# A change to a kernel

A Trainium2 kernel in raw Bass. Each change is traced through the code before it is run; then its result is given, and at the end why.

## The inputs

From the reference program:

~~~python
kernel_name = 'mk_conv_preact_d2_conv_nchw256_718ce3'
~~~

The reference program's inputs, by name, type and shape:

~~~text
x: float32 [4, 256, 64, 64]
L0_conv_w_off: float32 [27, 256, 3, 3]
L0_conv_b_off: float32 [27]
L0_conv_w_conv: float32 [256, 256, 3, 3]
L1_conv_w1: float32 [256, 256, 3, 3]
L1_conv_gamma1: float32 [256]
L1_conv_beta1: float32 [256]
L1_conv_w2: float32 [256, 256, 3, 3]
L1_conv_gamma2: float32 [256]
L1_conv_beta2: float32 [256]
~~~

## The kernel

This version passes the check below. Parts that the changes do not touch are left out, as marked.

~~~python
def build(nc, x, w_off, b_off, w_conv, w1, w2, bn_params, ident, group_avg, sel_hl, base, out):
    import concourse.bass as bass
    from concourse import mybir
    from contextlib import ExitStack
    F32, F32R, BF16, I32 = mybir.dt.float32, mybir.dt.float32r, mybir.dt.bfloat16, mybir.dt.int32
    ALU, ACT, AX = mybir.AluOpType, mybir.ActivationFunctionType, mybir.AxisListType
    ds = bass.ds
    NB, C, H, W = 4, 256, 64, 64
    CT = C // 128
    TAPS = 9
    RC = 8
    PX = RC * W
    NR = H // RC
    NCH = NB * NR
    PT = PX // 128
    NG = TAPS * PT
    RING = 12
    QP = 65
    NW = CT * TAPS * C
    EPS = 1e-5
    tbl = [nc.dram_tensor(f"quads{b}", (QP, QP, 4, C), F32).ap() for b in range(NB)]
    x1_d = nc.dram_tensor("x1", (NB, C, H, W), F32).ap()
    h1_d = nc.dram_tensor("h1", (NB, C, H, W), F32).ap()
    def rows_of(t, b, r0, n):
        v = t.rearrange("b (t c) h w -> b c t h w", c=128)
        return v[ds(b, 1), :, :, ds(r0, n), :].rearrange("b c t h w -> (b c) t (h w)")
    def flat(ap):
        return ap.rearrange("p t h w -> p t (h w)")
# ... lines 29 to 32 left out
    def need(eng, s, v):
        if not isinstance(v, int) or v > 0:
            eng.wait_ge(s, v)
    s_held = sem("held")
    def hold(eng, s, v):
        if isinstance(v, int) and v <= 0:
            return
        eng.wait_ge(s, v)
        eng.sem_inc(s_held, 1)
# ... lines 42 to 45 left out
    with outer, names:
# ... lines 47 to 50 left out
        class Chunk:
            def __init__(self, b, r, r_half, p, first, last):
                self.b, self.r, self.p, self.first, self.last = b, r, p, first, last
                self.n, self.half = b * NR + r, b * (NR // 2) + r_half
# ... lines 55 to 68 stand in the diff
            ST = sb(one, "ST", [128, 3, CT, PX])
            wconv = sb(one, "wconv", [128, CT, TAPS, C])
            woff = sb(one, "woff", [128, CT, TAPS, 64], F32R)
            xo = sb(one, "xo", [128, 2, CT, 10, W])
            xf = sb(one, "xf", [128, 2, CT, 10, W])
            po = sb(one, "po", [128, 2, 2, CT, 10, W + 2], F32R)
            pf = sb(one, "pf", [128, 2, 2, CT, 10, W + 2], F32R)
            yT = sb(one, "yT", [128, PT, C])
            om_c = sb(one, "om_c", [64, PX])
            om = sb(one, "om", [128, PT, 27])
            base_s = sb(one, "base_s", [128, NR, PT * 18])
            pos = sb(one, "pos", [128, 3, PT * 18])
            posi = sb(one, "posi", [128, PT * 18], I32)
            mk = sb(one, "mk", [128, 3, PT * TAPS])
            quad = sb(one, "quad", [128, NR, NG], I32)
            wts = sb(one, "wts", [128, NR, 4 * NG])
# ... lines 85 to 89 left out
            idn = sb(one, "idn", [128, 128])
            gavg = sb(one, "gavg", [128, 128])
# ... lines 92 to 95 left out
            st0 = sb(one, "st0", [128, CT, NR, 6])
            st1 = sb(one, "st1", [128, CT, NR, 6])
            mv = sb(one, "mv", [128, CT, 2])
            gm = sb(one, "gm", [128, CT, 2])
            gsq = sb(one, "gsq", [128, CT])
            sc0 = sb(one, "sc0", [128, CT])
            bi0 = sb(one, "bi0", [128, CT])
            sc1 = sb(one, "sc1", [128, CT])
            bi1 = sb(one, "bi1", [128, CT])
# ... lines 105 to 108 left out
            psX = ps(one, "psX", [128, 512])
            psT = ps(one, "psT", [128, CT, PX])
# ... lines 111 to 117 stand in the diff
            raw_off = ST[:, 0, :, :].rearrange("p t x -> p (t x)")[:, 0:CT * TAPS * 27].rearrange(
                "p (t k j) -> p t k j", t=CT, k=TAPS)
            zero_sb = xf[:, 0, :, :, :].rearrange("p t h w -> p (t h w)")[:, 0:2 * C]
# ... lines 121 to 123 left out
            z_stat = sem("z_stats_done")
# ... lines 125 to 127 left out
            s_gnst, s_gnmm, s_gnv, s_gnsq, s_gnok = sem("gn_moments"), sem("gn_group_sums"), sem("gn_var"), sem("gn_sqrt"), sem("gn_ready")
            s_gch, s_gsum = sem("gn_step"), sem("gn_aggregated")
            CREDIT = 2
            o_load = [sem(f"o_x_loaded{i}") for i in range(2)]
            o_y, o_hi, o_split, o_conv = sem("o_y_ready"), sem("o_hi_ready"), sem("o_split_ready"), sem("o_conv_done")
            o_tr, o_yt, o_tw = sem("o_y_transposed"), sem("o_yT_ready"), sem("o_table_written")
# ... lines 134 to 137 left out
            d_xl = [sem(f"d_xres_loaded{i}") for i in range(2)]
            d_x1, d_stat, d_store = sem("d_x1_ready"), sem("d_stats_done"), sem("d_x1_stored")
# ... lines 140 to 152 stand in the diff
            @block.sync
            def _(sp):
                for dst, src in ((idn[:], ident), (gavg[:], group_avg), (selhl[:], sel_hl),
# ... lines 156 to 158 left out
                    sp.dma_start(dst, src).then_inc(s_const, 16)
                sp.wait_ge(s_zero, 2)
                sp.dma_start(boff[0:27, :], b_off.rearrange("(a o) -> a o", o=1)).then_inc(s_const, 16)
                sp.sem_inc(f_store, CREDIT)
                sp.wait_ge(z_stat, CREDIT)
                def load_z(z):
                    hold(sp, z_stat, z.n - 1 + CREDIT)
                    sp.dma_start(xz[:, z.p], rows_of(x, z.b, z.r * RC, RC)).then_inc(z_load[z.p], 16)
                def one_time_loads():
                    sp.dma_start(stage, w1.rearrange("(t c) k o -> c t (k o)", c=128)).then_inc(s_wraw, 16)
                    sp.dma_start(wconv[:].rearrange("p t k o -> p t (k o)"),
                                 w_conv.rearrange("(t c) k o -> c t (k o)", c=128)).then_inc(s_wconv, 16)
                    table_border()
                def table_border():
                    sp.wait_ge(s_zero, 6)
                    rows = [tbl[b][y, :, 2 * q:2 * q + 2, :].rearrange("x q c -> x (q c)") for b in range(NB) for y, q in ((0, 0), (QP - 1, 1))]
                    cols = [tbl[b][:, xx, q, :] for b in range(NB) for xx, q in ((0, 0), (0, 2), (QP - 1, 1), (QP - 1, 3))]
                    for d in rows:
                        sp.dma_start(d, zero_sb[0:QP, 0:d.shape[1]]).then_inc(s_edge, 16)
                    sp.wait_ge(s_edge, 16 * len(rows))
                    for d in cols:
                        sp.dma_start(d, zero_sb[0:QP, 0:d.shape[1]]).then_inc(s_edge, 16)
                def store_x1(b, r, n):
                    hold(sp, d_x1, n + 1 + CREDIT)
                    sp.dma_start(rows_of(x1_d, b, r * RC, RC), x1c[:]).then_inc(d_store, 16)
                def load_f(f):
# ... lines 185 to 205 stand in the diff
                        if s == 1:
                            sp.wait_ge(s_edge, 16 * 6 * NB)
                        store_x1(s - 1, NR - 1, f.n + NR - 1)
                        hold(sp, d_store, 16 * (f.n + NR))
# ... lines 210 to 215 stand in the diff
                            for dy in range(2):
                                for dx in range(2):
                                    dst = tbl[o.b][ds(o.r * RC + h + 1 - dy, PT, step=2), 1 - dx:1 - dx + W, 2 * dy + dx, :]
                                    sp.dma_start(dst.rearrange("t x c -> x t c"),
                                                 yT[64 * h:64 * h + 64, :, :]).then_inc(o_tw, 16)
# ... lines 221 to 227 stand in the diff
            def _(pool):
                pool.memset(ones[:], 1.0).then_inc(s_zero, 1)
                pool.memset(boff[:], 0.0).then_inc(s_zero, 1)
                pool.memset(xf[:], 0.0).then_inc(s_zero, 1)
                pool.memset(po[:].bitcast(F32), 0.0).then_inc(s_zero, 1)
                pool.memset(pf[:].bitcast(F32), 0.0).then_inc(s_zero, 1)
                pool.memset(eps_t[:], EPS).then_inc(s_zero, 1)
                def emit(s, z, o, d, f):
                    if not d:
                        return
                    if d.first:
                        if s == 0:
                            pool.wait_ge(s_tern, 1)
                            pool.wait_ge(s_edge, 16 * 6 * NB)
                        hold(pool, o_tw, 128 * (d.n + NR))
                    hold(pool, o_idx, d.n + 1)
                    hold(pool, d_tr, TAPS * (d.n - 1) + CREDIT)
                    pool.tensor_copy(quad_c[:, d.p, :], quad[:, ds(d.r, 1), :].rearrange("p r i -> p (r i)")).then_inc(d_qpick, 1)
                    hold(pool, d_qpick, d.n + 1)
                    for i in range(NG):
                        if i % PT == RING % PT:
                            hold(pool, d_tr, TAPS * d.n + (i - RING) // PT + 1 + CREDIT)
                        pool.indirect_dma_start(
                            out=G[:, i % RING, :], out_offset=None, in_=tbl[d.b].rearrange("y x q c -> (y x) (q c)"),
                            in_offset=bass.IndirectOffsetOnAxis(ap=quad_c[:, d.p, i:i + 1], axis=0)).then_inc(d_g[i % RING], 16)
                schedule(pool, emit)
            @block.scalar
            def _(act):
# ... lines 256 to 258 left out
                def group_sqrt(norm):
                    act.wait_ge(s_gnv, NORMS.index(norm) + 1)
                    act.activation(gsq[:], gsq[:], ACT.Sqrt, bias=eps_t[:, 0:1]).then_inc(s_gnsq, 1)
                def om_evac(o):
                    act.wait_ge(o_conv, o.n + 1 + CREDIT)
                    act.activation(om_c[:], psA[0:64, :], ACT.Identity, bias=boff[:, 0:1], scale=1.0).then_inc(o_omc, 1)
                def om_turned(o):
                    act.wait_ge(o_om, o.n + 1)
                    need(act, o_idx, o.n)
# ... lines 268 to 277 stand in the diff
                            for t in range(PT):
                                i = PT * k + t
                                act.wait_ge(d_g[i % RING], 16 * (NG // RING * d.n + i // RING + 1))
                                g = G[:, i % RING, 0:C]
# ... lines 282 to 312 stand in the diff
                            act.wait_ge(f_stat, f.n + CREDIT)
# ... lines 314 to 331 stand in the diff
                def step(ins):
                    ins.then_inc(s_init, 1)
                    count[0] += 1
                    dve.wait_ge(s_init, count[0])
                for free in (f_split, o_split, d_x1, d_mac, z_stat, f_stat):
                    dve.sem_inc(free, CREDIT)
                dve.wait_ge(s_const, 112)
                dve.wait_ge(s_zero, 6)
                step(dve.memset(woff[:].bitcast(F32), 0.0))
                step(dve.tensor_copy(woff[:, :, :, 0:27], raw_off))
# ... lines 342 to 348 stand in the diff
                    step(dve.tensor_reduce(wst[:, 2:3], raw, AX.X, ALU.min))
                    dve.tensor_scalar(wst[:, 2:3], wst[:, 2:3], -1.0, None, ALU.mult).then_inc(s_wtr, 1)
                    dve.wait_ge(s_wrd, 2 * m + 1)
                    step(dve.tensor_reduce(wmm[:, 0:1], ps_w_row, AX.X, ALU.max))
                    dve.tensor_scalar(wmm[:, 1:3], idn[0:2, 0:2], wmm[:, 0:1], None, ALU.mult).then_inc(s_wtr, 1)
                    dve.wait_ge(s_wrd, 2 * m + 2)
                    step(dve.tensor_copy(wall[:, 0:3], ps_w[:, 0:3]))
                    step(dve.tensor_scalar(wall[:, 3:4], wall[:, 0:1], 1.0 / (C * C * TAPS), None, ALU.mult))
                    step(dve.tensor_tensor(wall[:, 1:2], wall[:, 1:2], wall[:, 3:4], ALU.subtract))
                    step(dve.scalar_tensor_tensor(wall[:, 2:3], wall[:, 2:3], -1.0, wall[:, 3:4], ALU.mult, ALU.subtract))
                    step(dve.tensor_tensor(wall[:, 4:5], wall[:, 1:2], wall[:, 2:3], ALU.subtract))
# ... lines 360 to 371 stand in the diff
                    ins.then_inc(s_gsum, 1)
                    dve.wait_ge(s_gsum, c + 1)
                    mean, var = mv[:, :, 0], mv[:, :, 1]
# ... lines 375 to 388 stand in the diff
                    dve.scalar_tensor_tensor(bias, gm[:, :, 0], -1.0, scale, ALU.mult, ALU.mult).then_inc(s_gnok, 1)
                def split(c, src, pad, y, hi, done, conv):
                    dve.wait_ge(y, c.n + 1)
                    dve.wait_ge(conv, c.n - 1 + CREDIT)
                    rows = slice(c.top, c.top + c.rows)
                    for t in range(CT):
                        i = dve.tensor_copy(pad[:, c.p, 0, t, rows, 1:W + 1], src[:, c.p, t, rows, :])
                    i.then_inc(hi, 1)
                    if c.first or c.last:
                        edge = 0 if c.first else 9
                        for part in range(2):
                            dve.memset(pad[:, c.p, part, :, edge, 1:W + 1].bitcast(F32), 0.0)
                    dve.wait_ge(hi, c.n + 1)
                    for t in range(CT):
                        i = dve.tensor_tensor(pad[:, c.p, 1, t, rows, 1:W + 1], src[:, c.p, t, rows, :],
                                              pad[:, c.p, 0, t, rows, 1:W + 1].bitcast(F32), ALU.subtract)
                    i.then_inc(done, 1)
                def finish_deform(b, r, n, p, half):
                    dve.wait_ge(d_conv, TAPS * (n + 1))
                    dve.wait_ge(d_xl[p], 16 * (half + 1))
                    need(dve, d_store, 16 * n)
                    dve.tensor_tensor(x1c[:], psD[:], xres[:, p], ALU.add).then_inc(d_x1, 1)
                    need(dve, d_x1, n + 1 + CREDIT)
                    for t in range(CT):
                        i = dve.bn_stats(st1[:, t, ds(r, 1), :].rearrange("p r s -> p (r s)"), x1c[:, t, :])
                    i.then_inc(d_stat, 1)
                def take_stats(z):
                    dve.wait_ge(z_load[z.p], 16 * (z.half + 1))
                    for t in range(CT):
                        i = dve.bn_stats(st0[:, t, ds(z.r, 1), :].rearrange("p r s -> p (r s)"), xz[:, z.p, t, :])
                    i.then_inc(z_stat, 1)
                def indices(o):
# ... lines 421 to 426 left out
                    v3 = lambda a: a.rearrange("p (t i) -> p t i", t=PT)
                    yx = lambda a, m: a.rearrange("p (t k m) -> p k t m", t=PT, m=2)[:, :, :, m]
                    kt = lambda a: a.rearrange("p (k t) -> p k t", t=PT)
# ... lines 430 to 440 left out
                    m9 = mk[:, 0, :].rearrange("p (t k) -> p k t", t=PT)
# ... lines 442 to 446 left out
                    go(dve.scalar_tensor_tensor(kt(mk[:, 1, :]), yx(Fl, 0), float(QP), yx(Fl, 1), ALU.mult, ALU.add))
# ... lines 448 to 454 stand in the diff
                        dve.tensor_copy(wts_c[:, d.p, :], wts[:, ds(d.r, 1), :].rearrange("p r i -> p (r i)")).then_inc(d_pick, 1)
                        dve.wait_ge(d_pick, d.n + 1)
                    for k in range(TAPS):
                        if d:
                            for q in range(1, 4):
                                for t in range(PT):
                                    i = PT * k + t
                                    g = G[:, i % RING, :]
                                    if q == 1:
                                        dve.wait_ge(d_m0, NG * d.n + i + 1 + CREDIT)
                                    else:
                                        dve.wait_ge(d_mac, 3 * NG * d.n + 3 * PT * k + PT * (q - 2) + t + 1 + CREDIT)
                                    dve.scalar_tensor_tensor(g[:, 0:C], g[:, q * C:(q + 1) * C], wts_c[:, d.p, q * NG + i:q * NG + i + 1],
                                                             g[:, 0:C], ALU.mult, ALU.add).then_inc(d_mac, 1)
                            if k == 0 and not d.first:
                                finish_deform(d.b, d.r - 1, d.n - 1, 1 - d.p, d.half if d.p else d.half - 1)
# ... lines 471 to 501 stand in the diff
            def _(pe):
                pe.wait_ge(s_zero, 6)
                pe.wait_ge(s_const, 112)
                def weight_extremes(m):
                    pe.wait_ge(s_wtr, 2 * m + 1)
                    pe.transpose(ps_w_row, wst[:, 1:3], idn[:]).then_inc(s_wrd, 1)
# ... lines 508 to 517 stand in the diff
                        for t in range(CT):
                            for part in range(2):
                                ins = pe.matmul(acc[:, oc, :].rearrange("p (h w) -> p h w", h=RC), w[:, t, tap, oc * m:(oc + 1) * m],
                                                pad[:, c.p, part, t, dy:dy + RC, dx:dx + W],
                                                start=(first and t == 0 and part == 0), stop=(last and t == CT - 1 and part == 1))
                    return ins
                def deform_tap(d, k):
                    pe.wait_ge(d_st, TAPS * d.n + k + 1)
                    if k == 0:
                        need(pe, d_x1, d.n + CREDIT)
                    for oc in range(CT):
                        for t in range(CT):
                            ins = pe.matmul(psD[:, oc, :], wconv[:, t, k, oc * 128:(oc + 1) * 128], ST[:, k % 3, t, :],
                                            start=(k == 0 and t == 0), stop=(k == TAPS - 1 and t == CT - 1))
# ... lines 532 to 538 stand in the diff
                def emit(s, z, o, d, f):
                    if s == -1 and o.first:
                        pe.wait_ge(s_woff, 1)
                    if s == 0 and d.first:
# ... lines 543 to 549 stand in the diff
                            for t in range(PT):
                                for c in range(CT):
                                    ins = pe.transpose(psT[:, c, t * 128:(t + 1) * 128],
                                                       G[:, (PT * k + t) % RING, c * 128:(c + 1) * 128], idn[:])
# ... lines 554 to 556 left out
                        if o:
                            for tap in O_TAPS.get(k, []):
                                if tap == 0:
                                    pe.wait_ge(o_split, o.n + 1 + CREDIT)
                                    need(pe, o_omc, o.n)
# ... lines 562 to 579 stand in the diff
                                    pe.wait_ge(f_split, f.n + 1 + CREDIT)
                                    pe.wait_ge(f_h, f.n + CREDIT)
                                ins = conv_tap(f, pf, qw, psF, tap, tap == 0, tap == TAPS - 1, 128)
                                if tap == TAPS - 1:
                                    ins.then_inc(f_conv, 1)
                    if d:
                        deform_tap(d, TAPS - 1)
                    if s == -1 and o.first:
# ... lines 588 to 597 stand in the diff
        two = ExitStack()
        names2 = ExitStack()
        with two, names2:
# ... lines 601 to 622 left out
            def batches(eng, emit):
                with eng.Fori(0, NB) as b:
                    walk(eng, lambda r, rh, p, first, last: emit(Chunk(b, r, rh, p, first, last)))
            block2 = two.enter_context(nc.Block())
            @block2.sync
            def _(sp):
                def emit(c):
                    hold(sp, g_split, c.n - 1 + CR)
                    sp.dma_start(flat(xg[:, c.p, :, c.top:c.top + c.rows, :]), rows_of(h1_d, c.b, c.y0, c.rows)).then_inc(g_load[c.p], 16)
                batches(sp, emit)
                hold(sp, g_conv, NCH + CR)
                def load_four(j):
                    for u in range(4):
                        b, r = j // 2, 4 * (j % 2) + u
                        hold(sp, e_st[u], 16 * j)
                        sp.dma_start(work[:, u, :].rearrange("p (t x) -> p t x", t=CT), rows_of(h1_d, b, r * RC, RC)).then_inc(e_lh[u], 16)
                        hold(sp, e_sum, 4 * j + u - 1 + CR)
                        sp.dma_start(work[:, 4 + u % 2, :].rearrange("p (t x) -> p t x", t=CT), rows_of(x1_d, b, r * RC, RC)).then_inc(e_lx[u % 2], 16)
                load_four(0)
                with sp.Fori(1, NCH // 4) as j:
                    load_four(j)
            @block2.gpsimd
            def _(pool):
                pool.memset(pg[:].bitcast(F32), 0.0).then_inc(g_zero, 1)
                def emit(c):
                    hold(pool, g_hi, c.n + 1)
                    rows = slice(c.top, c.top + c.rows)
                    if c.first or c.last:
                        edge = 0 if c.first else 9
                        for t in range(CT):
                            pool.memset(pg[:, c.p, 1, t, edge, 1:W + 1].bitcast(F32), 0.0)
                            pool.memset(pg[:, c.p, 0, t, edge, 1:W + 1].bitcast(F32), 0.0)
                    for t in range(CT):
                        i = pool.tensor_tensor(pg[:, c.p, 1, t, rows, 1:W + 1], xg[:, c.p, t, rows, :],
                                               pg[:, c.p, 0, t, rows, 1:W + 1].bitcast(F32), ALU.subtract)
                    i.then_inc(g_split, 1)
                pool.sem_inc(g_split, CR)
                batches(pool, emit)
                with pool.Fori(0, NCH // 4) as j:
                    for u in range(4):
                        hold(pool, e_sum, 4 * j + u + 1 + CR)
                        pool.dma_start(rows_of(out, j // 2, (4 * (j % 2) + u) * RC, RC),
                                       work[:, u, :].rearrange("p (t x) -> p t x", t=CT)).then_inc(e_st[u], 16)
                for u in range(4):
                    hold(pool, e_st[u], 16 * (NCH // 4))
            @block2.scalar
            def _(act):
                act.wait_ge(g_ag, 1)
                act.activation(sq[:], sq[:], ACT.Sqrt, bias=eps_t[:, 0:1]).then_inc(g_sq, 1)
                act.wait_ge(g_bn, 1)
                act.wait_ge(g_zero, 1)
                def emit(c):
                    act.wait_ge(g_load[c.p], 16 * (c.half + 1))
                    act.wait_ge(g_conv, c.n - 1 + CR)
                    rows = slice(c.top, c.top + c.rows)
                    for t in range(CT):
                        act.activation(pg[:, c.p, 0, t, rows, 1:W + 1], xg[:, c.p, t, rows, :], ACT.Relu,
                                       bias=bias_b[:, 0, t:t + 1], scale=scale_b[:, 0, t:t + 1])
                    for t in range(CT):
                        i = act.activation(xg[:, c.p, t, rows, :], xg[:, c.p, t, rows, :], ACT.Relu,
                                           bias=bias_b[:, 0, t:t + 1], scale=scale_b[:, 0, t:t + 1])
                    i.then_inc(g_hi, 1)
                batches(act, emit)
                act.wait_ge(g_ag, 2)
                act.activation(sq[:], sq[:], ACT.Sqrt, bias=eps_t[:, 0:1]).then_inc(g_sq, 1)
                act.wait_ge(g_bn, 2)
                with act.Fori(0, NCH // 4) as j:
                    def relu1(u):
                        act.wait_ge(e_lh[u], 16 * (j + 1))
                        for t in range(CT):
                            v = work[:, u, t * PX:(t + 1) * PX]
                            i = act.activation(v, v, ACT.Relu, bias=bias_b[:, 0, t:t + 1], scale=scale_b[:, 0, t:t + 1])
                        i.then_inc(e_r1, 1)
                    def relu2(u):
                        act.wait_ge(e_mac, 4 * j + u + 1)
                        for t in range(CT):
                            v = work[:, u, t * PX:(t + 1) * PX]
                            i = act.activation(v, v, ACT.Relu, bias=bias_b[:, 1, t:t + 1], scale=1.0)
# ... lines 701 to 707 left out
            def _(dve):
# ... lines 709 to 723 left out
                def emit(c):
                    dve.wait_ge(g_conv, c.n + 1 + CR)
                    dst = h2[:, :, ds(c.n * PX, PX)]
                    dve.tensor_copy(dst, psG[:, c.p]).then_inc(g_h, 1)
                    for t in range(CT):
                        i = dve.bn_stats(bn2_stats[:, t, ds(c.n, 1), :].rearrange("p r s -> p (r s)"), psG[:, c.p, t, :])
                    i.then_inc(g_stat, 1)
# ... lines 731 to 753 left out
            def _(pe):
                def emit(c):
                    pe.wait_ge(g_split, c.n + 1 + CR)
                    pe.wait_ge(g_stat, c.n - 1 + CR)
                    for tap in range(TAPS):
                        dy, dx = tap // 3, tap % 3
                        for oc in range(CT):
                            for t in range(CT):
                                for part in range(2):
                                    i = pe.matmul(psG[:, c.p, oc, :].rearrange("p (h w) -> p h w", h=RC), qw[:, t, tap, oc * 128:(oc + 1) * 128],
                                                  pg[:, c.p, part, t, dy:dy + RC, dx:dx + W],
                                                  start=(tap == 0 and t == 0 and part == 0),
                                                  stop=(tap == TAPS - 1 and t == CT - 1 and part == 1))
                    i.then_inc(g_conv, 1)
# ... lines 768 to 797 left out
~~~

## The check

Each version is built for the chip and then run in the instruction-level simulator with its race detector on. The run must end, and the outputs must be finite and agree with the reference within bounds. A version can fail by a data race, a semaphore race, a deadlock, NaN or inf, wrong values, a read of memory that it has not written, or a refusal by the build. The simulator fills memory that was never written with NaN and refuses most reads of bytes that still belong to an earlier tile. The race detector takes semaphore waits and drains, with what follows from them, as order. Queue order serves between TensorE's matmuls and transposes, except in the row-tile case below; on another engine it does not order a compute instruction's write after an earlier compute instruction's read, whatever the distance. It also counts as data races, when nothing orders them, two engines on one PSUM bank and 32-partition quadrant, reads included; two matmuls from different row tiles of one tiling mode into one bank and quadrant; and two Pool instructions in which different Q7 cores both read or both write the same 16 partitions, the cores being counted from each operand's start partition. A wait on an engine's compute instruction covers its earlier compute instructions. Most reads of SBUF or PSUM bytes last written under another tensor's name are refused, padding included.

## Change 1, to the kernel above

~~~diff
--- before.py
+++ after.py
@@ -55,14 +55,16 @@
                 self.top = 1 if first else 0
                 self.rows = 10 - (1 if first else 0) - (1 if last else 0)
                 self.y0 = r * RC - (0 if first else 1)
-            def before(self):
-                return Chunk(self.b, self.r - 1, self.half - self.b * (NR // 2) - (1 - self.p), 1 - self.p, False, False)
-        def walk(eng, emit):
+            def after(self):
+                return Chunk(self.b, self.r + 1, self.half - self.b * (NR // 2) + self.p, 1 - self.p, False,
+                             isinstance(self.r, int) and self.r + 1 == NR - 1)
+        def walk(eng, emit, peeled=1):
             emit(0, 0, 0, True, False)
-            with eng.Fori(0, NR // 2 - 1) as j:
+            with eng.Fori(0, (NR - 1 - peeled) // 2) as j:
                 emit(2 * j + 1, j, 1, False, False)
                 emit(2 * j + 2, j + 1, 0, False, False)
-            emit(NR - 1, NR // 2 - 1, 1, False, True)
+            for r in range(NR - peeled, NR):
+                emit(r, r // 2, r % 2, False, r == NR - 1)
         one = ExitStack()
         with one:
             G = sb(one, "G", [128, RING, 4 * C])
@@ -111,7 +113,8 @@
             psD = ps(one, "psD", [128, CT, PX])
             psF = ps(one, "psF", [128, CT, PX])
             ps_yT, ps_om = psX[:, 0:C], psX[:, 256:256 + PT * 27]
-            ps_gn = psF[:, 0, 0:2 * CT]
+            ps_gn0 = psX[:, 384:384 + 2 * CT]
+            ps_gn1 = psF[:, 0, 0:2 * CT]
             ps_w_row, ps_w = psD[0:2, 0, 0:128], psD[:, 1, 0:8]
             stage = G[:, 0:5, :].rearrange("p s c -> p (s c)")[:, 0:NW]
             tmpq = G[:, 5:10, :].rearrange("p s c -> p (s c)")[:, 0:NW]
@@ -140,13 +143,21 @@
             f_load = [sem(f"f_x1_loaded{i}") for i in range(2)]
             f_y, f_hi, f_split, f_conv = sem("f_y_ready"), sem("f_hi_ready"), sem("f_split_ready"), sem("f_conv_done")
             f_h, f_stat, f_store = sem("f_h1_ready"), sem("f_stats_done"), sem("f_h1_stored")
-            def schedule(eng, emit):
+            def schedule(eng, emit, ahead=False):
                 for s in range(-2, NB + 1):
                     def at(r, rh, p, first, last):
-                        emit(s, *(Chunk(b, r, rh, p, first, last) if 0 <= b < NB else None for b in (s + 2, s + 1, s, s - 1)))
-                    walk(eng, at)
-            O_TAPS = {1: [0, 1], 2: [2, 3], 3: [4], 4: [5, 6], 5: [7], 6: [8]}
-            F_TAPS = {2: [0], 3: [1, 2], 4: [3], 5: [4, 5], 6: [6], 7: [7, 8]}
+                        now = [Chunk(b, r, rh, p, first, last) if 0 <= b < NB else None for b in (s + 2, s + 1, s, s - 1)]
+                        if not ahead:
+                            return emit(s, *now)
+                        if last:
+                            then = (Chunk(s + 2, 0, 0, 0, True, False) if 0 <= s + 2 < NB else None, None)
+                        else:
+                            then = (now[1] and now[1].after(), now[3] and now[3].after())
+                        emit(s, *now, *then)
+                    walk(eng, at, 3 if ahead else 1)
+            O_TAPS = {0: [0, 1], 1: [2, 3], 2: [4, 5], 3: [6, 7], 4: [8]}
+            F_TAPS = {0: [0], 1: [1], 2: [2], 3: [3], 4: [4], 5: [5], 6: [6], 7: [7, 8]}
+            F_TAPS_FIRST = {3: [0, 1], 4: [2, 3], 5: [4, 5], 6: [6], 7: [7, 8]}
             NORMS = [(0, 0), (0, 1), (0, 2), (1, 0), (0, 3), (1, 1), (1, 2), (1, 3)]
             IXS = 13
             block = one.enter_context(nc.Block())
@@ -185,21 +196,19 @@
                     hold(sp, f_split, f.n - 1 + CREDIT)
                     sp.dma_start(flat(xf[:, f.p, :, f.top:f.top + f.rows, :]),
                                  rows_of(x1_d, f.b, f.y0, f.rows)).then_inc(f_load[f.p], 16)
-                def emit(s, z, o, d, f):
-                    if o:
-                        if s == -1 and o.first:
-                            one_time_loads()
-                        hold(sp, o_split, o.n - 1 + CREDIT)
-                        hold(sp, o_tr, PT * (o.n - 1) + CREDIT)
-                        sp.dma_start(flat(xo[:, o.p, :, o.top:o.top + o.rows, :]),
-                                     rows_of(x, o.b, o.y0, o.rows)).then_inc(o_load[o.p], 16)
-                    if f and not f.first:
-                        load_f(f)
+                def load_o(o):
+                    hold(sp, o_split, o.n - 1 + CREDIT)
+                    hold(sp, o_tr, PT * (o.n - 1) + CREDIT)
+                    sp.dma_start(flat(xo[:, o.p, :, o.top:o.top + o.rows, :]),
+                                 rows_of(x, o.b, o.y0, o.rows)).then_inc(o_load[o.p], 16)
+                def emit(s, z, o, d, f, o2, f2):
                     if d:
                         hold(sp, d_x1, d.n - 1 + CREDIT)
                         sp.dma_start(xres[:, d.p], rows_of(x, d.b, d.r * RC, RC)).then_inc(d_xl[d.p], 16)
                     if z:
                         load_z(z)
+                    if s == -1 and o.first:
+                        one_time_loads()
                     if d and not d.first:
                         store_x1(d.b, d.r - 1, d.n - 1)
                     if f and f.first:
@@ -210,6 +219,10 @@
                         load_f(f)
                         if s == NB:
                             sp.dma_start(stage, w2.rearrange("(t c) k o -> c t (k o)", c=128)).then_inc(s_wraw, 16)
+                    if f2:
+                        load_f(f2)
+                    if o2:
+                        load_o(o2)
                     if o:
                         hold(sp, o_yt, PT * (o.n + 1))
                         for h in range(2):
@@ -221,7 +234,7 @@
                     if f:
                         hold(sp, f_h, f.n + 1 + CREDIT)
                         sp.dma_start(rows_of(h1_d, f.b, f.r * RC, RC), h1c[:]).then_inc(f_store, 16)
-                schedule(sp, emit)
+                schedule(sp, emit, ahead=True)
                 hold(sp, f_store, 16 * NCH + CREDIT)
                 hold(sp, d_store, 16 * NCH)
             @block.gpsimd
@@ -268,10 +281,20 @@
                     act.activation(om[:].rearrange("p t j -> p (t j)"), ps_om, ACT.Copy).then_inc(o_sig, 1)
                     act.activation(mk[:, 0, :].rearrange("p (t k) -> p t k", t=PT),
                                    ps_om.rearrange("p (t j) -> p t j", t=PT)[:, :, 18:27], ACT.Sigmoid).then_inc(o_sig, 1)
-                def emit(s, z, o, d, f):
+                def normalise(c, src, load, scale, bias, ready, norm):
+                    hold(act, load[c.p], 16 * (c.half + 1))
+                    if c.first:
+                        act.wait_ge(s_gnok, NORMS.index(norm) + 1)
+                    for t in range(CT):
+                        v = src[:, c.p, t, c.top:c.top + c.rows, :]
+                        i = act.activation(v, v, ACT.Identity, bias=bias[:, t:t + 1], scale=scale[:, t:t + 1])
+                    i.then_inc(ready, 1)
+                def emit(s, z, o, d, f, o2, f2):
                     for k in range(TAPS):
                         if f and f.first and k == 1:
                             group_sqrt((1, f.b))
+                        if z and z.last and k == 6:
+                            group_sqrt((0, z.b))
                         if d:
                             if k == 0:
                                 act.wait_ge(d_pick, d.n + 1)
@@ -282,31 +305,23 @@
                                 act.activation(g, g, ACT.Copy, scale=wts_c[:, d.p, i:i + 1]).then_inc(d_m0, 1)
                             if k > 0:
                                 st_evac(d, k - 1)
-                        if o and k == 0:
-                            hold(act, o_load[o.p], 16 * (o.half + 1))
-                            if o.first:
-                                act.wait_ge(s_gnok, NORMS.index((0, o.b)) + 1)
-                            for t in range(CT):
-                                v = xo[:, o.p, t, o.top:o.top + o.rows, :]
-                                i = act.activation(v, v, ACT.Identity, bias=bi0[:, t:t + 1], scale=sc0[:, t:t + 1])
-                            i.then_inc(o_y, 1)
-                            if not o.first:
-                                om_evac(o.before())
-                        if o and k == 2 and not o.first:
-                            om_turned(o.before())
-                        if o and 3 <= k < 3 + PT:
-                            act.wait_ge(o_tr, PT * o.n + k - 2 + CREDIT)
-                            if k == 3:
+                        if o and 2 <= k < 2 + PT:
+                            act.wait_ge(o_tr, PT * o.n + k - 1 + CREDIT)
+                            if k == 2:
                                 need(act, o_tw, 128 * o.n)
-                            act.activation(yT[:, k - 3, :], ps_yT, ACT.Copy).then_inc(o_yt, 1)
-                        if f and k == 1:
-                            if f.first:
-                                act.wait_ge(s_gnok, NORMS.index((1, f.b)) + 1)
-                            hold(act, f_load[f.p], 16 * (f.half + 1))
-                            for t in range(CT):
-                                v = xf[:, f.p, t, f.top:f.top + f.rows, :]
-                                i = act.activation(v, v, ACT.Identity, bias=bi1[:, t:t + 1], scale=sc1[:, t:t + 1])
-                            i.then_inc(f_y, 1)
+                            act.activation(yT[:, k - 2, :], ps_yT, ACT.Copy).then_inc(o_yt, 1)
+                        if f and f.first and k == 1:
+                            normalise(f, xf, f_load, sc1, bi1, f_y, (1, f.b))
+                        if f2 and k == 4:
+                            normalise(f2, xf, f_load, sc1, bi1, f_y, None)
+                        if o2 and not o2.first and k == 5:
+                            normalise(o2, xo, o_load, sc0, bi0, o_y, None)
+                        if o and k == 5:
+                            om_evac(o)
+                        if o and k == 7:
+                            om_turned(o)
+                        if o2 and o2.first and k == 7:
+                            normalise(o2, xo, o_load, sc0, bi0, o_y, (0, o2.b))
                         if f and k == 8:
                             act.wait_ge(f_conv, f.n + 1 + CREDIT)
                             act.wait_ge(f_store, 16 * f.n + CREDIT)
@@ -314,18 +329,13 @@
                             act.activation(h1c[:], psF[:], ACT.Copy).then_inc(f_h, 1)
                     if d:
                         st_evac(d, TAPS - 1)
-                    if o and o.last:
-                        om_evac(o)
-                        om_turned(o)
-                    if z and z.last:
-                        group_sqrt((0, z.b))
                 def st_evac(d, k):
                     need(act, d_tr, TAPS * d.n + k + 1 + CREDIT)
                     need(act, d_conv, TAPS * d.n + k - 2)
                     act.activation(ST[:, k % 3], psT[:], ACT.Copy).then_inc(d_st, 1)
                 for free in (f_h, d_m0):
                     act.sem_inc(free, CREDIT)
-                schedule(act, emit)
+                schedule(act, emit, ahead=True)
             @block.vector
             def _(dve):
                 count = [0]
@@ -342,7 +352,7 @@
                 for t in range(CT):
                     i = dve.tensor_tensor(woff[:, t, :, 32:59], raw_off[:, t], woff[:, t, :, 0:27].bitcast(F32), ALU.subtract)
                 i.then_inc(s_woff, 1)
-                def ternary(m, raw):
+                def ternary_limits(m, raw):
                     dve.wait_ge(s_wraw, 16 * (m + 1))
                     dve.tensor_reduce(wst[:, 0:1], raw, AX.X, ALU.add)
                     dve.tensor_reduce(wst[:, 1:2], raw, AX.X, ALU.max)
@@ -360,12 +370,13 @@
                     step(dve.tensor_scalar(wall[:, 4:5], wall[:, 4:5], 1.0 / 3.0, None, ALU.mult))
                     step(dve.tensor_tensor(wall[:, 5:6], wall[:, 2:3], wall[:, 4:5], ALU.add))
                     step(dve.tensor_tensor(wall[:, 6:7], wall[:, 1:2], wall[:, 4:5], ALU.subtract))
+                def ternary_compare(raw):
                     step(dve.tensor_scalar(tmpq, raw, wall[:, 3:4], wall[:, 6:7], ALU.subtract, ALU.is_gt))
                     step(dve.tensor_scalar(raw, raw, wall[:, 3:4], wall[:, 5:6], ALU.subtract, ALU.is_lt))
                 def ternary_out():
                     dve.tensor_tensor(qw[:].rearrange("p t k o -> p (t k o)"), tmpq, stage, ALU.subtract).then_inc(s_tern, 1)
                 GS = 5
-                def group_norm(norm, stats, scale, bias):
+                def norm_moments(norm, stats):
                     c = NORMS.index(norm)
                     for t in range(CT):
                         ins = dve.bn_aggr(mv[:, t, :], stats[:, t].rearrange("p r s -> p (r s)"))
@@ -375,14 +386,18 @@
                     dve.tensor_tensor(gsq[:], mean, mean, ALU.mult).then_inc(s_gch, 1)
                     dve.wait_ge(s_gch, GS * c + 1)
                     dve.tensor_tensor(var, var, gsq[:], ALU.add).then_inc(s_gnst, 1)
+                def norm_variance(norm):
+                    c = NORMS.index(norm)
                     dve.wait_ge(s_gnmm, c + 1)
-                    dve.tensor_copy(gm[:].rearrange("p k m -> p (k m)"), ps_gn).then_inc(s_gch, 1)
+                    dve.tensor_copy(gm[:].rearrange("p k m -> p (k m)"), ps_gn1 if norm[0] else ps_gn0).then_inc(s_gch, 1)
                     dve.wait_ge(s_gch, GS * c + 2)
                     dve.tensor_tensor(gsq[:], gm[:, :, 0], gm[:, :, 0], ALU.mult).then_inc(s_gch, 1)
                     dve.wait_ge(s_gch, GS * c + 3)
                     dve.tensor_tensor(gsq[:], gm[:, :, 1], gsq[:], ALU.subtract).then_inc(s_gch, 1)
                     dve.wait_ge(s_gch, GS * c + 4)
                     dve.tensor_scalar(gsq[:], gsq[:], 0.0, None, ALU.max).then_inc(s_gnv, 1)
+                def norm_scale(norm, scale, bias):
+                    c = NORMS.index(norm)
                     dve.wait_ge(s_gnsq, c + 1)
                     dve.reciprocal(scale, gsq[:]).then_inc(s_gch, 1)
                     dve.wait_ge(s_gch, GS * c + 5)
@@ -448,7 +463,7 @@
                     if not (isinstance(o.b, int) and o.b == 0):
                         dve.wait_ge(d_qpick, o.n - NR + 1)
                     dve.tensor_copy(quad[:, ds(o.r, 1), :].rearrange("p r i -> p (r i)"), mk[:, 1, :]).then_inc(o_idx, 1)
-                def emit(s, z, o, d, f):
+                def emit(s, z, o, d, f, o2, f2):
                     if d:
                         need(dve, d_mac, 3 * NG * (d.n - 1) + CREDIT)
                         need(dve, d_m0, NG * (d.n - 1) + CREDIT)
@@ -471,31 +486,40 @@
                         if k == 0 and f and f.first:
                             finish_deform(s - 1, NR - 1, f.n + NR - 1, 1, f.half + NR // 2 - 1)
                             dve.wait_ge(d_stat, NR * s)
-                            group_norm((1, s - 1), st1, sc1[:], bi1[:])
-                        if o and k == 0:
-                            split(o, xo, po, o_y, o_hi, o_split, o_conv)
-                        if f and k == 1:
+                            norm_moments((1, s - 1), st1)
+                            norm_variance((1, s - 1))
+                            norm_scale((1, s - 1), sc1[:], bi1[:])
+                        if f and f.first and k == 1:
                             split(f, xf, pf, f_y, f_hi, f_split, f_conv)
-                        if o and k == 2 and not o.first:
-                            indices(o.before())
-                        if z and k == 4:
+                        if z and k == 2:
                             take_stats(z)
+                        if z and z.last and k == 3:
+                            dve.wait_ge(z_stat, NR * (s + 3) + CREDIT)
+                            norm_moments((0, z.b), st0)
+                        if z and z.last and k == 4:
+                            norm_variance((0, z.b))
+                        if z and z.last and k == 6:
+                            norm_scale((0, z.b), sc0[:], bi0[:])
+                        if f2 and k == 4:
+                            split(f2, xf, pf, f_y, f_hi, f_split, f_conv)
+                        if o2 and k == (7 if o2.first else 6):
+                            split(o2, xo, po, o_y, o_hi, o_split, o_conv)
+                        if o and k == 8:
+                            indices(o)
                     if f:
                         dve.wait_ge(f_h, f.n + 1 + CREDIT)
                         for t in range(CT):
                             ins = dve.bn_stats(bn1_stats[:, t, ds(f.n, 1), :].rearrange("p r s -> p (r s)"), h1c[:, t, :])
                         ins.then_inc(f_stat, 1)
                     if s == -1 and o.first:
-                        ternary(0, stage)
+                        ternary_limits(0, stage)
+                    if s == -1 and o.last:
+                        ternary_compare(stage)
                         ternary_out()
                     if s == NB and f.first:
-                        ternary(1, stage)
-                    if o and o.last:
-                        indices(o)
-                    if z and z.last:
-                        dve.wait_ge(z_stat, NR * (s + 3) + CREDIT)
-                        group_norm((0, z.b), st0, sc0[:], bi0[:])
-                schedule(dve, emit)
+                        ternary_limits(1, stage)
+                        ternary_compare(stage)
+                schedule(dve, emit, ahead=True)
                 dve.wait_ge(f_conv, NCH + CREDIT)
                 ternary_out()
             @block.tensor
@@ -508,10 +532,10 @@
                     pe.wait_ge(s_wtr, 2 * m + 2)
                     pe.matmul(ps_w[:, 0:1], ones[:], wst[:, 0:1], start=True, stop=True)
                     pe.matmul(ps_w[:, 1:3], ones[0:2, :], wmm[:, 1:3], start=True, stop=True).then_inc(s_wrd, 1)
-                def group_sums(norm, h1_chunks):
-                    need(pe, f_h, h1_chunks + CREDIT)
+                def group_sums(norm):
                     pe.wait_ge(s_gnst, NORMS.index(norm) + 1)
-                    pe.matmul(ps_gn, gavg[:], mv[:].rearrange("p k m -> p (k m)"), start=True, stop=True).then_inc(s_gnmm, 1)
+                    pe.matmul(ps_gn1 if norm[0] else ps_gn0, gavg[:], mv[:].rearrange("p k m -> p (k m)"),
+                              start=True, stop=True).then_inc(s_gnmm, 1)
                 def conv_tap(c, pad, w, acc, tap, first, last, m):
                     dy, dx = tap // 3, tap % 3
                     for oc in range(acc.shape[1]):
@@ -532,7 +556,6 @@
                     ins.then_inc(d_conv, 1)
                 def turn_om(o):
                     pe.wait_ge(o_omc, o.n + 1)
-                    need(pe, o_yt, PT * (o.n + 1))
                     for t in range(PT):
                         ins = pe.matmul(ps_om[:, t * 27:(t + 1) * 27], om_c[:, t * 128:(t + 1) * 128], selhl[:], start=True, stop=True)
                     ins.then_inc(o_om, 1)
@@ -543,7 +566,12 @@
                         pe.wait_ge(s_wconv, 16)
                     for k in range(TAPS):
                         if f and f.first and k == 1:
-                            group_sums((1, f.b), f.n)
+                            need(pe, f_h, f.n + CREDIT)
+                            group_sums((1, f.b))
+                        if z and z.last and k == 5:
+                            if o:
+                                pe.wait_ge(o_yt, PT * (o.n + 1))
+                            group_sums((0, z.b))
                         if d:
                             need(pe, d_mac, 3 * NG * d.n + 3 * PT * (k + 1) + CREDIT)
                             need(pe, d_st, TAPS * d.n + k)
@@ -562,18 +590,21 @@
                                 ins = conv_tap(o, po, woff, psA[0:64, :].rearrange("p (o x) -> p o x", o=1), tap, tap == 0, tap == TAPS - 1, 64)
                                 if tap == TAPS - 1:
                                     ins.then_inc(o_conv, 1)
-                            if k == 1 and not o.first:
-                                turn_om(o.before())
-                            if k == 2:
+                            if k == 6:
+                                pe.wait_ge(o_yt, PT * (o.n + 1))
+                                if z and z.last:
+                                    pe.wait_ge(s_gnv, NORMS.index((0, z.b)) + 1)
+                                turn_om(o)
+                            if k == 1:
                                 need(pe, o_sig, 2 * o.n)
-                            if 2 <= k < 2 + PT:
-                                need(pe, o_yt, PT * o.n + k - 2)
+                            if 1 <= k < 1 + PT:
+                                need(pe, o_yt, PT * o.n + k - 1)
                                 for c in range(CT):
                                     ins = pe.transpose(ps_yT[:, c * 128:(c + 1) * 128],
-                                                       xo[:, o.p, c, 1 + 2 * (k - 2):3 + 2 * (k - 2), :].rearrange("p h w -> p (h w)"), idn[:])
+                                                       xo[:, o.p, c, 1 + 2 * (k - 1):3 + 2 * (k - 1), :].rearrange("p h w -> p (h w)"), idn[:])
                                 ins.then_inc(o_tr, 1)
                         if f:
-                            for tap in F_TAPS.get(k, []):
+                            for tap in (F_TAPS_FIRST if f.first else F_TAPS).get(k, []):
                                 if tap == 0:
                                     if s == 1 and f.first:
                                         pe.wait_ge(s_tern, 1)
@@ -588,10 +619,6 @@
                         weight_extremes(0)
                     if s == NB and f.first:
                         weight_extremes(1)
-                    if o and o.last:
-                        turn_om(o)
-                    if z and z.last:
-                        group_sums((0, z.b), f.n + 1 if f else 0)
                 for free in (f_conv, o_conv, o_tr, d_tr):
                     pe.sem_inc(free, CREDIT)
                 schedule(pe, emit)
~~~

### Trace

1. Hunks in order.
- `before()` becomes `after()`; `walk` peels 1 or 3 trips.
- `ps_gn` splits into `ps_gn0` (psX columns 384:388) and `ps_gn1` (psF).
- `schedule(ahead)` adds `o2`, `f2`; `O_TAPS`/`F_TAPS` move earlier, and `F_TAPS_FIRST` is new.
- SP: `load_o`, and loads one chunk ahead.
- ACT: `normalise`, evacuation of yT at k 2..5, `om_evac` at 5, `om_turned` at 7, `group_sqrt` for z at 6.
- DVE: `ternary` and `group_norm` are split into parts; splits run one chunk ahead; `indices(o)` moves to k=8.
- PE: `group_sums` at k=5, transposes at k 1..4, `turn_om` at k=6.

2. Do the walks agree? With peeled=3, `Fori(0, 2)` gives r=1..4 and then 5, 6, 7. With peeled=1, `Fori(0, 3)` gives 1..6 and then 7. Both cover 0..7. For peeled r, `r // 2` and `r % 2` are (2,1), (3,0), (3,1), matching the looped numbering. `after()`: r=0, p=0 gives half 0, p=1; r=1, p=1 gives half 1, p=0; r=4 gives half 2, p=1. The `last` flag needs an int r: r=6 is peeled, so chunk 7 gets `last=True` with 9 rows. Register r=4 leads to r=5, correctly not last. Pool and PE keep the five-argument `emit` and the default `ahead=False`; SP, ACT and DVE take seven.

3. Is each chunk normalised and split exactly once? o chunk 0 of image s+2 comes as `o2.first` in trip r=7 of stage s; chunks 1..7 come through `after()`. At s=-2, r=7 this yields o(0,0), consumed at s=-1. f chunk 0 keeps its own path at k=1 and chunks 1..7 come as `f2`. At the last r, `f2` is None. Each is covered once.

4. Buffer reuse of xo. `load_o(o2)` holds `o_split` at o2.n-1+2 and `o_tr` at 4(o2.n-1)+2, so chunk o2.n-2, the previous user of that parity, is split and transposed. `load_f(f2)` holds `f_split` at f2.n-1+2 in the same way. x1 rows for f2 belong to the image whose stores were held at `hold(sp, d_store, 16 * (f.n + NR))` when f was first. The zero border source in xf stays intact until `sp.wait_ge(s_edge, 16 * 6 * NB)` at s=1, before any f load. po reuse: `split` waits `conv` at c.n-1+2, meaning conv of c.n-2 is done.

5. psX now holds three regions in one bank: ps_yT, ps_om and ps_gn0. The Trainium skill says that two engines in one bank and quadrant collide even at disjoint columns, so every pair needs a wait.
- Transposes at k=1 follow `need(pe, o_sig, 2 * o.n)`, so ACT's reads of the earlier ps_om are over; each later one waits for the previous copy through `o_yt`.
- `group_sums` at k=5 waits `o_yt` at 4(o.n+1): all four ACT reads are finished.
- DVE reads ps_gn0 in `norm_variance`. `turn_om` at k=6 waits `s_gnv`, whose increment comes from a later instruction of that chain, so the read is covered.
- At s=-2 there is no o. The next PE write to psX is stage -1's transpose, after tap 0's `o_split` wait at k=0. That split follows `s_gnok` and therefore the DVE read.
- om_turned at ACT k=7 waits `o_om`, and PE leaves psX alone until the next k=1.
No conflicting pair is left unordered.

6. psF: `ps_gn1` is written at f.first k=1 after `f_h` at f.n+2, so ACT has read the last h1 chunk. Tap 0 of the first chunk is at k=3, behind `f_split` f.n+1, itself after DVE's read of ps_gn1. Later chunks start at k=0 behind `f_h`.

7. Deadlock around z.last (r=7, a stage with d, o, z). DVE k=4 waits `s_gnmm`, from PE k=5. PE before that needs `d_mac` of tap 4, issued on DVE at the top of k=4 before the wait, and `o_yt` of the fourth copy at ACT k=5. ACT k=5 needs tap 5's gathers, which need `d_tr` of tap 2, and `st_evac(4)`, from PE k=4. Nothing there needs DVE beyond tap 4. ACT k=6 `group_sqrt` stands before tap 6 and needs only `s_gnv`. DVE k=6 does tap 6's macs after ACT's m0, then `norm_scale` after the sqrt. ACT k=7 normalises o2 after `s_gnok`, and DVE k=7 splits. PE k=6 needs DVE tap 6, which precedes the `s_gnsq` wait. ACT `st_evac(6)` at k=7 needs PE k=6, whose `turn_om` needs `o_omc` (ACT k=5). No cycle is visible. Lines 554 to 556 are left out, so the position of the earlier `deform_tap` is unseen; a tap k-1 there would need ACT k, and tap 0 also `d_x1` from DVE k=0.

8. Deadlock at f.first. DVE k=0 does its macs, then finish and norm, waiting for PE `group_sums` at k=1, which precedes PE's tap 1. PE k=0 needs tap 0's macs and the already split o. ACT `group_sqrt` at k=1 precedes its tap 1. PE k=3 waits for the split made at DVE k=1. This closes.

9. SP order. A trip waits for `d_x1` (DVE k=0), then loads f2 and o2 before holding `o_yt` (ACT k=5). ACT k=4 and k=5 need exactly those loads, which precede the hold. ACT k=2 needs `o_tw` of the previous trip, whose DMAs were issued then. This also runs forward.

10. Could `indices(o)`, now in the same trip as d, overwrite rows d still uses? o.r equals d.r. wts row r was copied to wts_c behind `d_pick` at the start of the trip; quad row r is overwritten after `d_qpick` at o.n-8+1 = d.n+1, Pool's pick of this trip. DVE and Pool then use only the copies. Indices of the last chunk finish before the next stage's r=7 pick, through `o_idx`. mk and om are rewritten by ACT only after `need(act, o_idx, o.n)`.

11. sc0/bi0 are rewritten at z.last k=6. ACT's last use, for chunk 7, was in trip r=6, and DVE waited `o_y` for it. sc1/bi1 are guarded alike by `f_y`. The s_gch counts are 1, then 3, then 1, totalling `GS = 5`, and the NORMS order matches: (0,2), (1,0), (0,3), (1,1). gsq between k=4 and k=6 has no other writer than ACT's sqrt, and `norm_scale` waits `s_gnsq`.

12. Ternary: limits are made at o.first, compare and out at o.last of s=-1. stage and tmpq live in G; Pool's first gather waits `s_tern`. wall is last stepped and no printed line touches it between. At s=NB limits and compare stay together, and the final `ternary_out` waits for all f convs.

13. Weighing. The riskiest new access is ps_gn0 beside ps_om and ps_yT; `pe.wait_ge(s_gnv, ...)` and the `o_yt` wait before `group_sums` close it. No fault was found on the printed lines. The remaining risk lies in omitted lines and in the larger unrolled program. The forecast is a pass.

Verdict before the run: it passes the check (chance of passing: 83 in 100).

### Result

The version passed the check.

## Why change 1 passed

A near version deadlocked:

~~~text
DeadlockException: Deadlock detected!
simulate(): machine quiescent with 14 timeline(s) still parked — deadlock:
  Core 0: DVE waits for PE, PE waits for ACT, ACT waits for DVE.
  The program has branches, so an instruction said to be still to come may never run.
  Core 0: DVE is stuck at I-8386 (TensorCopy, kernel.py:392): gn_group_sums (Sem116) is 1 and must be >= 2. PE I-17964 (Matmult, kernel.py:537) would add 1, but comes 1 instruction after I-17963, where PE is stuck; 6 more instructions would add to it.
  Core 0: PE is stuck at I-17963 (Ev
~~~

From that version to this one:

~~~diff
--- before.py
+++ after.py
@@ -294,5 +294,5 @@
                         if f and f.first and k == 1:
                             group_sqrt((1, f.b))
-                        if z and z.last and k == 5:
+                        if z and z.last and k == 6:
                             group_sqrt((0, z.b))
                         if d:
@@ -499,5 +499,5 @@
                         if z and z.last and k == 4:
                             norm_variance((0, z.b))
-                        if z and z.last and k == 5:
+                        if z and z.last and k == 6:
                             norm_scale((0, z.b), sc0[:], bi0[:])
                         if f2 and k == 4:
~~~

At the last trip of a stage that has both `o` and `z`, three waits meet. DVE at k=4 runs `norm_variance`, which waits for PE's group sums. PE at k=5 first waits `pe.wait_ge(o_yt, PT * (o.n + 1))`, so it needs ACT's fourth yT copy. That copy is made at ACT k=5, under `if o and 2 <= k < 2 + PT`. ACT's `group_sqrt((0, z.b))` needs `s_gnv` from DVE, and it stands near the top of a tap, ahead of the copy.

At `k == 6` the fourth copy is already issued. PE passes, DVE gets its sums, and `s_gnv` arrives.

In the near version `group_sqrt` stood at `k == 5`, so ACT waited for DVE before the copy that PE wanted. The message gives this ring: "DVE waits for PE, PE waits for ACT, ACT waits for DVE". DVE's TensorCopy finds `gn_group_sums` at 1 and needs 2, which fits norm (0, 1), at s=-1. Norm (0, 0) runs at s=-2, where `o` is None and the `o_yt` wait is skipped, so the count reached 1. The message breaks off at PE's stuck instruction; that it is the `o_yt` wait is likely.

The deciding rule comes from the code: each engine's stream blocks at a wait, so the copy cannot run past the square root.

On a chip. No chip run of this version is shown, and a pass in the simulator leaves that open.

The trace in hindsight. The forecast was right. Step 7 decided it: "`o_yt` of the fourth copy at ACT k=5", then "ACT k=6 `group_sqrt` stands before tap 6 and needs only `s_gnv`". The near version moved exactly that order and hung. Step 13 ranked `ps_gn0` in psX as the riskiest access; its closures hold, while the near run shows the wait order as the tighter margin. Step 7 left the place of the earlier `deform_tap` open because those lines are left out; the pass settles for the simulator that no cycle comes from there. Step 13's doubt about omitted lines and program size is settled in the same way.

To carry over. When a reduction is split into stages spread over the taps of several engines, list for each engine what its stream issues before each new wait, and check that an increment another engine needs to answer that wait is not queued behind it. Try the first trip in which every condition on these waits holds, since earlier trips may skip the wait that closes the ring.
